# Per-parity storage for the softmax row sums and their reciprocals in a fused layernorm, causal attention and gated FFN kernel

A Trainium2 kernel in raw Bass for eight cores, reviewed for correctness before it was run.

## The reference

~~~python
import numpy as np
import jax
import jax.numpy as jnp
def _softmax(x, axis=-1):
    return jax.nn.softmax(x, axis=axis)
def _gelu(x):
    return jax.nn.gelu(x, approximate=True)
def _silu(x):
    return jax.nn.silu(x)
def _sigmoid(x):
    return jax.nn.sigmoid(x)
def _layernorm(x, axis=-1, eps=1e-5):
    m = jnp.mean(x, axis=axis, keepdims=True)
    v = jnp.var(x, axis=axis, keepdims=True)
    return (x - m) / jnp.sqrt(v + eps)
def _scatter_add(tgt, idx, src, axis=0):
    return tgt.at[idx].add(src)
def _segment_sum(src, seg, n):
    return jax.ops.segment_sum(src, seg, n)
kernel_name = 'mk_recurrent_d1_jaxref_1024_42da5b'
def setup_inputs(seed: int = 0):
    np.random.seed(seed)
    _w = jnp.asarray
    def _L0_attn_setup():
        import jax, jax.numpy as jnp
        import numpy as np
        DIM_IN, DIM_OUT, DIM_INNER = (1024, 1024, 512)
        key = jax.random.key(seed)
        k1, k2, k3, k4 = jax.random.split(key, 4)
        x = jax.random.normal(k1, (4, 2048, DIM_IN), dtype=jnp.float32)
        w_qkv = jax.random.uniform(k2, (DIM_INNER * 3, DIM_IN), dtype=jnp.float32, minval=-1.0, maxval=1.0) / np.sqrt(DIM_IN)
        w_out = jax.random.uniform(k3, (DIM_OUT, DIM_INNER), dtype=jnp.float32, minval=-1.0, maxval=1.0) / np.sqrt(DIM_INNER)
        b_out = jax.random.uniform(k4, (DIM_OUT,), dtype=jnp.float32, minval=-1.0, maxval=1.0) / np.sqrt(DIM_INNER)
        return {'x': x, 'w_qkv': w_qkv, 'w_out': w_out, 'b_out': b_out}
    _L0_attn_in = _L0_attn_setup()
    def _L0_ffn_setup():
        import jax, jax.numpy as jnp
        import numpy as np
        DIM = 1024
        HIDDEN = 3072
        SCALE = 1.0 / 127.0
        def _dequant(w_int, dtype):
            return w_int.astype(dtype) * jnp.asarray(SCALE, dtype)
        key = jax.random.key(seed)
        k_x, k_g, k_u, k_d = jax.random.split(key, 4)
        x = jax.random.normal(k_x, (4, 2048, DIM), dtype=jnp.float32)
        w_gate = jax.random.randint(k_g, (HIDDEN, DIM), -127, 128, dtype=jnp.int32)
        w_up = jax.random.randint(k_u, (HIDDEN, DIM), -127, 128, dtype=jnp.int32)
        w_down = jax.random.randint(k_d, (DIM, HIDDEN), -127, 128, dtype=jnp.int32)
        return {'x': x, 'w_gate': w_gate, 'w_up': w_up, 'w_down': w_down}
    _L0_ffn_in = _L0_ffn_setup()
    _d = {
        "L0_attn_x": _L0_attn_in["x"],
        "L0_attn_w_qkv": _L0_attn_in["w_qkv"],
        "L0_attn_w_out": _L0_attn_in["w_out"],
        "L0_attn_b_out": _L0_attn_in["b_out"],
        "L0_ffn_w_gate": _L0_ffn_in["w_gate"],
        "L0_ffn_w_up": _L0_ffn_in["w_up"],
        "L0_ffn_w_down": _L0_ffn_in["w_down"],
    }
    _x0 = _d["L0_attn_x"]
    _d["L0_attn_x"] = jax.random.normal(jax.random.fold_in(jax.random.key(seed), 1), (8, 2048, 1024), dtype=_x0.dtype)
    del _x0
    return _d
def reference(L0_attn_x, L0_attn_w_qkv, L0_attn_w_out, L0_attn_b_out, L0_ffn_w_gate, L0_ffn_w_up, L0_ffn_w_down):
    def _L0_attn_ref(x, w_qkv, w_out, b_out):
        import jax, jax.numpy as jnp
        import numpy as np
        DIM_IN, DIM_OUT, DIM_INNER = (1024, 1024, 512)
        scale = DIM_INNER ** (-0.5)
        qkv = jnp.einsum('bnd,ed->bne', x, w_qkv)
        q, k, v = jnp.split(qkv, 3, axis=-1)
        sim = jnp.einsum('bid,bjd->bij', q, k) * scale
        n = sim.shape[-1]
        causal = jnp.tril(jnp.ones((n, n), dtype=bool))
        sim = jnp.where(causal[None], sim, -jnp.finfo(sim.dtype).max)
        attn = jax.nn.softmax(sim, axis=-1)
        out = jnp.einsum('bij,bjd->bid', attn, v)
        return jnp.einsum('bnd,od->bno', out, w_out) + b_out
    def _L0_ffn_ref(x, w_gate, w_up, w_down):
        import jax, jax.numpy as jnp
        import numpy as np
        DIM = 1024
        HIDDEN = 3072
        SCALE = 1.0 / 127.0
        def _dequant(w_int, dtype):
            return w_int.astype(dtype) * jnp.asarray(SCALE, dtype)
        wg = _dequant(w_gate, x.dtype)
        wu = _dequant(w_up, x.dtype)
        wd = _dequant(w_down, x.dtype)
        gate = jnp.einsum('bsd,hd->bsh', x, wg)
        up = jnp.einsum('bsd,hd->bsh', x, wu)
        h = jax.nn.silu(gate) * up
        return jnp.einsum('bsh,dh->bsd', h, wd)
    x = L0_attn_x
    xn = _layernorm(x, axis=-1)
    s = _L0_attn_ref(xn, L0_attn_w_qkv, L0_attn_w_out, L0_attn_b_out)
    g = _silu(_L0_ffn_ref(xn, L0_ffn_w_gate, L0_ffn_w_up, L0_ffn_w_down))
    x = x + s * g
    return x
~~~

## The kernel before

This version read memory that it had not written, or went out of bounds:

~~~text
RuntimeError: Attempt to read data for sbuf tensor rsum_55 (id: 18) accessed memory that's uninitialized
~~~

~~~python
import math
import contextlib
import numpy as np
import concourse.bass as bass
import concourse.mybir as mybir
import concourse.bass_utils as _bu
from concourse.bass_utils import run_bass_kernel_spmd
F32 = mybir.dt.float32
FP16 = mybir.dt.float16
I32 = mybir.dt.int32
AF = mybir.ActivationFunctionType
ALU = mybir.AluOpType
AX = mybir.AxisListType
T = 2048
D = 1024
DQ = 512
HID = 3072
NT = T // 128
KD = D // 128
KQ = DQ // 128
EPS = 1e-5
C_ATT = 1.0 / math.sqrt(DQ)
C127 = 1.0 / 127.0
C127SQ = 1.0 / (127.0 * 127.0)
NEG = -1.0e30
SA = 64.0
SP = 16.0
SG = 1.0 / 16.0
SD = 64.0
SH = 1.0 / 512.0
ENGINES = ("sy", "gp", "te", "ve", "se")
A11, A12, A22, S1, S2, S3, S4 = range(7)
LEFT = {1: A11, 2: A12, 3: S4, 4: A22, 5: S1, 6: S2, 7: S3}
B11, B12, B21, B22 = range(4)
T1, T2, T3, N4 = range(4)
RIGHT = {1: ("b", B11), 2: ("b", B21), 3: ("b", B22), 4: ("t", N4),
         5: ("t", T1), 6: ("t", T2), 7: ("t", T3)}
NTB = 4
NCELL = 6
CELL_STEPS = [("g", 1), ("g", 6), ("g", 5), ("u", 1), ("u", 6), ("u", 5), ("g", 2),
              ("g", 3), ("g", 7), ("u", 2), ("u", 3), ("u", 7), ("g", 4), ("u", 4)]
DOWN_STEPS = [1, 6, 5, 2, 7, 3, 4]
NSLOT = NCELL * len(CELL_STEPS) + NCELL * len(DOWN_STEPS)
NGRP = NSLOT // 2
RING = 11
class Queues:
    def __init__(self):
        self.ops = {e: [] for e in ENGINES}
        self.cnt = {}
        self.seen = {e: {} for e in ENGINES}
    def sem(self, name):
        self.cnt[name] = 0
    def wait(self, eng, *toks):
        for tok in toks:
            if tok is None:
                continue
            sem, val = tok
            assert 0 < val <= self.cnt[sem], (eng, tok, self.cnt[sem])
            if self.seen[eng].get(sem, 0) < val:
                self.seen[eng][sem] = val
                self.ops[eng].append(("w", sem, val))
    def op(self, eng, fn, inc=True):
        sem = {"te": "pe", "ve": "ve", "se": "se", "gp": "gp"}[eng]
        self.ops[eng].append(("c", fn, sem if inc else None, 1))
        if not inc:
            return None
        self.cnt[sem] += 1
        return (sem, self.cnt[sem])
    def dma(self, eng, out, in_, sem):
        self.ops[eng].append(("c", lambda e: e.dma_start(out=out, in_=in_), sem, 16))
        self.cnt[sem] += 16
        return (sem, self.cnt[sem])
    def tok(self, sem):
        return (sem, self.cnt[sem])
def build_program():
    nc = bass.Bass("TRN2", target_bir_lowering=False)
    x_d = nc.dram_tensor("x", [T, D], F32, kind="ExternalInput")
    wqkvT_d = nc.dram_tensor("wqkvT", [D, 3 * DQ], F32, kind="ExternalInput")
    woutT_d = nc.dram_tensor("woutT", [DQ, D], F32, kind="ExternalInput")
    brow_d = nc.dram_tensor("brow", [1, D], F32, kind="ExternalInput")
    wprep_d = nc.dram_tensor("wprep", [3 * NCELL, 128, 4, 1024], I32, kind="ExternalInput")
    ident_d = nc.dram_tensor("ident", [128, 128], F32, kind="ExternalInput")
    mask_d = nc.dram_tensor("mask", [128, 128], F32, kind="ExternalInput")
    out_d = nc.dram_tensor("out", [T, D], F32, kind="ExternalOutput")
    sscr_d = nc.dram_tensor("sscr", [T, D], F32)
    xs_d = nc.dram_tensor("xs_scr", [8, 128, 2, 7, 4, 128], FP16)
    wst_d = nc.dram_tensor("wst_scr", [128, NSLOT, 1024], FP16)
    off = [16896]
    def place(name, shape, dtype, at=None):
        nbytes = int(np.prod(shape[1:])) * mybir.dt.size(dtype)
        o = off[0] if at is None else at
        o = (o + 31) // 32 * 32
        t = nc.alloc_sbuf_tensor_at(name, list(shape), dtype, offset=o)
        off[0] = max(off[0], o + nbytes)
        assert off[0] <= 229200, (name, off[0])
        return t.ap()
    ident = place("identf", [128, 128], F32)
    maskt = place("maskt", [128, 128], F32)
    bbc_off = (off[0] + 31) // 32 * 32
    b_bc = place("b_bc", [128, D], F32)
    brow = place("brow_s", [1, D], F32, at=bbc_off)
    ones1 = place("ones1", [1, 128], F32)
    st12 = place("st12", [128, 2, 12], F32)
    mv = place("mv", [128, 2, 2], F32)
    stdv = place("stdv", [128, 2], F32)
    inv = place("inv", [128, 2], F32)
    negmi = place("negmi", [128, 2], F32)
    negmax = place("negmax", [128, 1], F32)
    negcm = place("negcm", [128, 1], F32)
    rsum = place("rsum", [128, 2], F32)
    invr = place("invr", [128, 2], F32)
    epsb = place("epsb", [128, 1], F32)
    base = (off[0] + 31) // 32 * 32
    def at(kb):
        return base + int(kb * 1024)
    xnT = (place("xnT_hi", [128, NT, KD, 128], FP16, at=at(0)),
           place("xnT_lo", [128, NT, KD, 128], FP16, at=at(32)))
    qT = (place("qT_hi", [128, KQ, T], FP16, at=at(64)), place("qT_lo", [128, KQ, T], FP16, at=at(80)))
    kT = (place("kT_hi", [128, KQ, T], FP16, at=at(96)), place("kT_lo", [128, KQ, T], FP16, at=at(112)))
    vtk = (place("v_hi", [128, NT, DQ], FP16, at=at(128)), place("v_lo", [128, NT, DQ], FP16, at=at(144)))
    sfp = place("s_fp", [128, 4, 512], F32, at=at(72))
    ssp = place("s_sp", [128, 2, 4, 512], FP16, at=at(88))
    wvf = place("wvf", [128, KD, DQ], F32, at=at(96))
    wvh = place("wvh", [128, KD, DQ], FP16, at=at(112))
    wvl = place("wvl", [128, KD, DQ], FP16, at=at(120))
    R3 = 160
    xt = place("xt", [128, 2, D], F32, at=at(R3))
    xnsc = place("xnsc", [128, 2, D], F32, at=at(R3 + 8))
    pfull = place("pfull", [128, T], F32, at=at(R3))
    pT = (place("pT_hi", [128, NT, 128], FP16, at=at(R3 + 8)),
          place("pT_lo", [128, NT, 128], FP16, at=at(R3 + 12)))
    wqf = place("wqf", [128, 2, KD, 128], F32, at=at(R3 + 16))
    wqh = place("wqh", [128, 2, KD, 128], FP16, at=at(R3 + 24))
    wql = place("wql", [128, 2, KD, 128], FP16, at=at(R3 + 28))
    wo = (place("wo_hi", [128, KQ, D], FP16, at=at(R3 + 16)),
          place("wo_lo", [128, KQ, D], FP16, at=at(R3 + 24)))
    oaT = [(place(f"oaT_hi{i}", [128, KQ, 128], FP16, at=at(R3 + 33 + 2 * i)),
            place(f"oaT_lo{i}", [128, KQ, 128], FP16, at=at(R3 + 34 + 2 * i))) for i in range(2)]
    stl = [place("stl0", [128, D], F32, at=at(R3 + 37)), place("stl1", [128, D], F32, at=at(60))]
    wof = [place("wof_st", [128, D], F32, at=at(R3 + 37)),
           place("wof_st2", [128, D], F32, at=at(R3 + 33))]
    sbf = place("sbf", [128, KD, 128], F32, at=at(R3 + 33))
    pb = [place(f"pb{i}", [128, 4, 1024], FP16, at=at(28 + 8 * i)) for i in range(2)]
    tbuf = [place(f"tb{i}", [128, 4, 1024], FP16, at=at(44 + 8 * i)) for i in range(2)]
    xs = place("xs", [128, 2, 2, 7, 4, 128], FP16, at=at(0))
    ring_at = [28 + 4 * i for i in range(9)] + [64, 68]
    ring = [place(f"ring{i}", [128, 2, 1024], FP16, at=at(ring_at[i])) for i in range(RING)]
    fh = place("fh", [128, 7, 512], F32, at=at(72))
    g_s1 = place("g_s1", [128, 512], F32, at=at(86))
    g_s15 = place("g_s15", [128, 512], F32, at=at(88))
    g_u2 = place("g_u2", [128, 512], F32, at=at(90))
    g_c11 = place("g_c11", [128, 512], F32, at=at(92))
    u_s1 = place("u_s1", [128, 512], F32, at=at(94))
    hA = (place("hA_hi", [128, 7, 12, 256], FP16, at=at(96)),
          place("hA_lo", [128, 7, 12, 256], FP16, at=at(138)))
    u_s15 = place("u_s15", [128, 512], F32, at=at(180))
    u_u2 = place("u_u2", [128, 512], F32, at=at(182))
    d_s1 = [place(f"d_s1{i}", [128, 512], F32, at=at(184 + 2 * i)) for i in range(2)]
    d_g = [place(f"d_g{i}", [128, 512], F32, at=at(188 + 2 * i)) for i in range(2)]
    sx = [place(f"sx{i}", [128, 2, 512], F32, at=at(192 + 4 * i)) for i in range(2)]
    d_u2 = [fh[:, 3], fh[:, 4]]
    d_s15 = [fh[:, 5], fh[:, 6]]
    ps = nc.alloc_psum_tensor("ps", [128, 4096], F32).ap()
    psA = ps[:, 0:2048]
    psB = ps[:, 2048:3072]
    psC = ps[:, 3072:4096]
    def bank(b):
        return ps[:, b * 512:(b + 1) * 512]
    k = Queues()
    sems = (["pe", "ve", "se", "gp", "dC", "dX0", "dX1", "dWq0", "dWq1", "dWv", "dWo", "dS0", "dS1",
             "dP0", "dP1", "dQ0", "dQ1", "dZ0", "dZ1", "dXS", "dL0", "dL1"]
            + [f"dO{i}" for i in range(8)]
            + [f"rg{i}" for i in range(RING)])
    for s in sems:
        k.sem(s)
    def copy(eng, out, in_, scale=None):
        if eng == "se":
            if scale is None:
                return k.op("se", lambda e: e.activation(out, in_, AF.Copy))
            return k.op("se", lambda e: e.activation(out, in_, AF.Copy, scale=scale))
        return k.op("ve", lambda e: e.tensor_copy(out, in_))
    def tt(out, a, b, op):
        return k.op("ve", lambda e: e.tensor_tensor(out, a, b, op))
    def stt(out, a, sc, b, op0, op1):
        return k.op("ve", lambda e: e.scalar_tensor_tensor(out, a, sc, b, op0, op1))
    def mm(out, lhsT, rhs, start, stop, inc=False, shared=False):
        return k.op("te", lambda e: e.matmul(out, lhsT, rhs, start=start, stop=stop,
                                             skip_group_check=shared), inc=inc)
    def mm_group(out, terms):
        n = len(terms)
        tok = None
        for j, (lhsT, rhs) in enumerate(terms):
            tok = mm(out, lhsT, rhs, j == 0, j == n - 1, inc=(j == n - 1))
        return tok
    def three(a, b):
        return [(a[0], b[0]), (a[0], b[1]), (a[1], b[0])]
    k.dma("sy", ident, ident_d.ap(), "dC")
    k.dma("sy", maskt, mask_d.ap(), "dC")
    t_const = k.dma("sy", brow, brow_d.ap(), "dC")
    k.op("ve", lambda e: e.memset(ones1, 1.0))
    t_ones = k.op("ve", lambda e: e.memset(epsb, EPS))
    k.wait("te", t_const, t_ones)
    for n in range(2):
        t_b = mm(psB[:, n * 512:(n + 1) * 512], ones1, brow[:, n * 512:(n + 1) * 512], True, True, inc=(n == 1))
    k.wait("ve", t_b)
    ve_bbc = copy("ve", b_bc, psB)
    x_r = x_d.ap().rearrange("(i p) d -> i p d", p=128)
    wq_r = wqkvT_d.ap().rearrange("(c p) e -> p c e", p=128)
    order = []
    for z in range(8):
        order += [z, z + 8]
    se_ln = [None] * NT
    xn_evac = [None] * NT
    ps_free = [None] * NT
    pe_tr_half = [None] * NT
    wsplit = [None] * 8
    wuse = [None] * 8
    qk_free = {}
    qk_rr = [0]
    x_tok = [None] * NT
    wq_tok = [None] * 8
    for i in range(2):
        x_tok[i] = k.dma("sy", xt[:, i], x_r[order[i]], f"dX{i}")
    t_wv = k.dma("sy", wvf, wq_r[:, :, 1024:1536], "dWv")
    def wq_load(mi):
        if mi >= 2:
            k.wait("sy", wsplit[mi - 2])
        wq_tok[mi] = k.dma("sy", wqf[:, mi % 2], wq_r[:, :, mi * 128:(mi + 1) * 128], f"dWq{mi % 2}")
    def w_split(mi):
        k.wait("ve", wq_tok[mi])
        if mi >= 2:
            k.wait("ve", wuse[mi - 2])
        t = k.op("ve", lambda e: e.tensor_scalar_mul(wqh[:, mi % 2], wqf[:, mi % 2], SA))
        k.wait("ve", t)
        wsplit[mi] = stt(wql[:, mi % 2], wqf[:, mi % 2], SA, wqh[:, mi % 2], ALU.mult, ALU.subtract)
    def wv_split(lo, hi):
        k.wait("ve", t_wv)
        t = k.op("ve", lambda e: e.tensor_scalar_mul(wvh[:, lo:hi], wvf[:, lo:hi], SA))
        k.wait("ve", t)
        return stt(wvl[:, lo:hi], wvf[:, lo:hi], SA, wvh[:, lo:hi], ALU.mult, ALU.subtract)
    def next_bank():
        b = qk_rr[0] % 4
        qk_rr[0] += 1
        k.wait("te", *qk_free.get(b, ()))
        return b
    def evac_split(b, src, dst_hi, dst_lo, before=()):
        k.wait("se", k.tok("pe"), *before)
        t = copy("se", dst_hi, src)
        k.wait("ve", t, *before)
        qk_free[b] = (tt(dst_lo, src, dst_hi, ALU.subtract),)
    def v_group(hh, tc, ready):
        k.wait("te", ready, t_wvs)
        b = next_bank()
        cols = slice(hh * 256, (hh + 1) * 256)
        terms = []
        for kc in range(KD):
            terms += three([xnT[0][:, tc, kc], xnT[1][:, tc, kc]], [wvh[:, kc, cols], wvl[:, kc, cols]])
        src = bank(b)[:, 0:256]
        mm_group(src, terms)
        evac_split(b, src, vtk[0][:, tc, cols], vtk[1][:, tc, cols])
    def qk_group(mi, n, ready, before=()):
        k.wait("te", ready, wsplit[mi])
        b = next_bank()
        terms = []
        for kc in range(KD):
            terms += three([wqh[:, mi % 2, kc], wql[:, mi % 2, kc]],
                           [xnT[0][:, 4 * n:4 * n + 4, kc], xnT[1][:, 4 * n:4 * n + 4, kc]])
        mm_group(bank(b), terms)
        dst = qT if mi < 4 else kT
        cols = slice(n * 512, (n + 1) * 512)
        evac_split(b, bank(b), dst[0][:, mi % 4, cols], dst[1][:, mi % 4, cols], before)
    wq_load(0)
    wq_load(1)
    def ln_chain(i):
        p = i % 2
        k.wait("ve", x_tok[i])
        k.op("ve", lambda e: e.bn_stats(st12[:, p, 0:6], xt[:, p, 0:512]))
        t = k.op("ve", lambda e: e.bn_stats(st12[:, p, 6:12], xt[:, p, 512:1024]))
        k.wait("ve", t)
        t = k.op("ve", lambda e: e.bn_aggr(mv[:, p], st12[:, p]))
        k.wait("se", t)
        t = k.op("se", lambda e: e.activation(stdv[:, p:p + 1], mv[:, p, 1:2], AF.Sqrt, bias=epsb))
        k.wait("ve", t)
        if i >= 2:
            k.wait("ve", se_ln[i - 2])
        t = k.op("ve", lambda e: e.reciprocal(inv[:, p:p + 1], stdv[:, p:p + 1]))
        k.wait("ve", t)
        t = k.op("ve", lambda e: e.tensor_scalar(negmi[:, p:p + 1], mv[:, p, 0:1], inv[:, p:p + 1], -1.0,
                                                 ALU.mult, ALU.mult))
        k.wait("se", t)
        if i >= 2:
            k.wait("se", pe_tr_half[i - 2][1])
        se_ln[i] = k.op("se", lambda e: e.activation(xnsc[:, p], xt[:, p], AF.Identity,
                                                     bias=negmi[:, p:p + 1], scale=inv[:, p:p + 1]))
        if i + 2 < NT:
            k.wait("sy", se_ln[i])
            x_tok[i + 2] = k.dma("sy", xt[:, p], x_r[order[i + 2]], f"dX{p}")
    spill_tok = [None]
    def xn_evac_even(i):
        j = order[i]
        for half in range(2):
            cs = slice(4 * half, 4 * half + 4)
            src = psC[:, half * 512:(half + 1) * 512].rearrange("p (c n) -> p c n", c=4)
            k.wait("se", pe_tr_half[i][half])
            t = copy("se", xnT[0][:, j, cs], src)
            k.wait("ve", t)
            xn_evac[i] = tt(xnT[1][:, j, cs], src, xnT[0][:, j, cs], ALU.subtract)
    def xn_evac_odd(i):
        j = order[i]
        z = j - 8
        k.wait("se", pe_tr_half[i][1])
        if i >= 2:
            k.wait("se", xn_evac[i - 2], s_done[0])
        t_sb = copy("se", sbf.rearrange("p c n -> p (c n)"), psB)
        ps_free[i] = t_sb
        k.wait("se", t_sb)
        t = copy("se", xnT[0][:, j], sbf)
        k.wait("ve", t_sb, t)
        xn_evac[i] = tt(xnT[1][:, j], sbf, xnT[0][:, j], ALU.subtract)
        lo, hi = psC[:, 0:512], psC[:, 512:1024]
        s21 = sbf[:, 0:4].rearrange("p c n -> p (c n)")
        s22 = sbf[:, 4:8].rearrange("p c n -> p (c n)")
        k.wait("ve", sp_lo[0])
        t1 = tt(sfp[:, 0], s21, s22, ALU.add)
        s_done[0] = tt(sfp[:, 2], lo, s21, ALU.subtract)
        k.wait("ve", t1)
        t2 = tt(sfp[:, 1], sfp[:, 0], lo, ALU.subtract)
        k.wait("ve", t2)
        t4 = tt(sfp[:, 3], hi, sfp[:, 1], ALU.subtract)
        ps_free[i - 1] = t4
        k.wait("se", t4, spill_tok[0])
        t = copy("se", ssp[:, 0], sfp)
        k.wait("ve", t)
        t_lo = tt(ssp[:, 1], sfp, ssp[:, 0], ALU.subtract)
        sp_lo[0] = t_lo
        for hl in range(2):
            k.wait("gp", xn_evac[i - 1])
            k.dma("gp", xs_d.ap()[z, :, hl, 0:2], xnT[hl][:, z].rearrange("p (a c) n -> p a c n", a=2), f"dZ{z % 2}")
            k.wait("gp", xn_evac[i])
            k.dma("gp", xs_d.ap()[z, :, hl, 2], xnT[hl][:, j, 4:8], f"dZ{z % 2}")
            k.wait("gp", t_lo)
            spill_tok[0] = k.dma("gp", xs_d.ap()[z, :, hl, 3:7],
                                 ssp[:, hl].rearrange("p s (c n) -> p s c n", c=4), f"dZ{z % 2}")
    s_done = [None]
    sp_lo = [None]
    ln_chain(0)
    ln_chain(1)
    wv_split(0, 4)
    t_wvs = wv_split(4, 8)
    for i in range(NT):
        k.wait("te", se_ln[i])
        pst = psC if i % 2 == 0 else psB
        if i == 1:
            k.wait("te", ve_bbc)
        if i >= 2:
            k.wait("te", ps_free[i - 2], xn_evac[i - 2])
        halves = []
        for half in range(2):
            for c4 in range(4):
                c = half * 4 + c4
                o = pst[:, c * 128:(c + 1) * 128]
                i_ = xnsc[:, i % 2, c * 128:(c + 1) * 128]
                t = k.op("te", lambda e, o=o, i_=i_: e.transpose(o, i_, ident), inc=(c4 == 3))
            halves.append(t)
        pe_tr_half[i] = halves
        if i == 8 or i == 9:
            qk_group(i - 8, 0, xn_evac[7])
            qk_group(i - 8, 2, xn_evac[7])
        if i >= 2:
            for tc in ([0, 1] if i == 2 else [i - 1]):
                v_group(0, order[tc], xn_evac[tc])
                v_group(1, order[tc], xn_evac[tc])
        if i % 2 == 0:
            xn_evac_even(i)
        else:
            xn_evac_odd(i)
        if i + 2 < NT:
            ln_chain(i + 2)
        if i == 1:
            w_split(0)
            w_split(1)
    for n in (1, 3):
        qk_group(0, n, xn_evac[NT - 1])
        qk_group(1, n, xn_evac[NT - 1])
    v_group(0, order[NT - 1], xn_evac[NT - 1])
    v_group(1, order[NT - 1], xn_evac[NT - 1])
    wuse[0] = wuse[1] = k.tok("pe")
    wq_load(2)
    wq_load(3)
    w_split(2)
    for mi in range(2, 8):
        if mi + 1 < 8:
            w_split(mi + 1)
        for n in range(4):
            qk_group(mi, n, xn_evac[NT - 1], before=(sp_lo[0], spill_tok[0]) if mi < 4 else ())
        wuse[mi] = k.tok("pe")
        if mi + 2 < 8:
            wq_load(mi + 2)
    p1_done = (k.tok("ve"), k.tok("se"))
    pe_qkv = k.tok("pe")
    k.wait("gp", k.tok("dZ0"), k.tok("dZ1"), pe_qkv)
    for pr in range(2):
        xs_tok = k.dma("gp", xs[:, pr], xs_d.ap()[pr], "dXS")
    NUNIT = 3 * NCELL
    st_tok = [None] * NUNIT
    ld_tok = [None] * NUNIT
    def prep_load(u):
        if u >= 2:
            k.wait("gp", st_tok[u - 2])
        ld_tok[u] = k.dma("gp", pb[u % 2], wprep_d.ap()[u], f"dP{u % 2}")
    def prep_slot(u, pr):
        kind, c = u // NCELL, u % NCELL
        if kind == 2:
            return NCELL * len(CELL_STEPS) + NCELL * DOWN_STEPS.index(pr) + c
        return len(CELL_STEPS) * c + CELL_STEPS.index(("gu"[kind], pr))
    def prep_unit(u):
        b, t_ = pb[u % 2], tbuf[u % 2]
        k.wait("ve", ld_tok[u])
        if u >= 2:
            k.wait("ve", st_tok[u - 2])
        a1 = tt(t_[:, T1], b[:, B12], b[:, B11], ALU.subtract)
        tt(t_[:, T3], b[:, B22], b[:, B12], ALU.subtract)
        k.wait("ve", a1)
        a2 = tt(t_[:, T2], b[:, B22], t_[:, T1], ALU.subtract)
        k.wait("ve", a2)
        a4 = tt(t_[:, N4], b[:, B21], t_[:, T2], ALU.subtract)
        k.wait("sy", ld_tok[u], a4)
        for pr in range(1, 8):
            where, j = RIGHT[pr]
            src = (b if where == "b" else t_)[:, j]
            st_tok[u] = k.dma("sy", wst_d.ap()[:, prep_slot(u, pr)], src, f"dQ{u % 2}")
        if u + 2 < NUNIT:
            prep_load(u + 2)
    prep_load(0)
    prep_load(1)
    se_exp = [None] * NT
    pe_sc = [None] * NT
    ve_mask = [None] * NT
    ptr_done = [None] * NT
    inv_ok = [None] * NT
    oa_ok = [None] * NT
    sc_free = {b: p1_done for b in range(4)}
    tr_free = {4: p1_done, 5: p1_done}
    av_free = p1_done
    out_free = p1_done
    stl_sent = [None, None]
    def sc_base(i):
        return 1024 if i < 8 and i % 2 else 0
    def scores(i):
        qi = slice(i * 128, (i + 1) * 128)
        ncols = (i + 1) * 128
        for b in range((ncols + 511) // 512):
            nb = min(512, ncols - b * 512)
            kj = slice(b * 512, b * 512 + nb)
            lo = sc_base(i) + b * 512
            k.wait("te", *sc_free[lo // 512])
            terms = []
            for kc in range(KQ):
                terms += three([qT[0][:, kc, qi], qT[1][:, kc, qi]], [kT[0][:, kc, kj], kT[1][:, kc, kj]])
            pe_sc[i] = mm_group(ps[:, lo:lo + nb], terms)
    def sc_mask(i):
        lo = sc_base(i) + i * 128
        dg = ps[:, lo:lo + 128]
        k.wait("ve", pe_sc[i])
        ve_mask[i] = tt(dg, dg, maskt, ALU.add)
    def softmax(i):
        row = ps[:, sc_base(i):sc_base(i) + (i + 1) * 128]
        k.wait("ve", ve_mask[i])
        if i:
            k.wait("ve", se_exp[i - 1])
        t = k.op("ve", lambda e: e.reduce_max(negmax, row, axis=AX.X, negate=True))
        k.wait("ve", t)
        t = k.op("ve", lambda e: e.tensor_scalar_mul(negcm, negmax, C_ATT / (SA * SA)))
        k.wait("se", t)
        if i:
            k.wait("se", ptr_done[i - 1])
        if i >= 2:
            k.wait("se", inv_ok[i - 2])
        se_exp[i] = k.op("se", lambda e: e.activation(pfull[:, 0:(i + 1) * 128], row, AF.Exp, bias=negcm,
                                                      scale=C_ATT / (SA * SA), accum_out=rsum[:, i % 2:i % 2 + 1]))
        for b in range((i + 4) // 4):
            sc_free[sc_base(i) // 512 + b] = (se_exp[i],)
    scores(0)
    sc_mask(0)
    softmax(0)
    wo_r = woutT_d.ap().rearrange("(c p) o -> p c o", p=128)
    wo_lo = [None] * KQ
    for hw in range(KQ):
        if hw >= 2:
            k.wait("se", wo_lo[hw - 2])
        t = k.dma("se", wof[hw % 2], wo_r[:, hw], "dWo")
        k.wait("se", t, wsplit[7], wuse[7])
        t2 = copy("se", wo[0][:, hw], wof[hw % 2], scale=SD)
        k.wait("ve", t, t2)
        wo_lo[hw] = stt(wo[1][:, hw], wof[hw % 2], SD, wo[0][:, hw], ALU.mult, ALU.subtract)
    ring_tok = [None] * (NTB * NGRP)
    ring_use = [None] * (NTB * NGRP)
    RING_A = 8
    def ring_load(n):
        if n >= NTB * NGRP:
            return
        gi = n % NGRP
        if n >= RING:
            k.wait("sy", ring_use[n - RING])
        elif n >= RING_A:
            k.wait("sy", k.tok("pe"), *stl_sent)
        if n < RING:
            k.wait("sy", st_tok[NUNIT - 1], st_tok[NUNIT - 2])
        ring_tok[n] = k.dma("sy", ring[n % RING], wst_d.ap()[:, 2 * gi:2 * gi + 2], f"rg{n % RING}")
    def turn(i, g, ready):
        b = 4 + g % 2
        k.wait("te", se_exp[i], *tr_free[b])
        jmax = min(4, i + 1 - g * 4)
        for j4 in range(jmax):
            j = g * 4 + j4
            o = bank(b)[:, j4 * 128:(j4 + 1) * 128]
            i_ = pfull[:, j * 128:(j + 1) * 128]
            t = k.op("te", lambda e, o=o, i_=i_: e.transpose(o, i_, ident), inc=(j4 == jmax - 1))
        ptr_done[i] = t
        src = bank(b).rearrange("p (c n) -> p c n", c=4)[:, 0:jmax]
        gs = slice(g * 4, g * 4 + jmax)
        k.wait("se", t)
        t2 = copy("se", pT[0][:, gs], src, scale=SP)
        k.wait("ve", t2)
        done = stt(pT[1][:, gs], src, SP, pT[0][:, gs], ALU.mult, ALU.subtract)
        tr_free[b] = (done,)
        ready.append(done)
    def values(i, ready):
        nonlocal av_free
        k.wait("te", *av_free)
        for j in range(i + 1):
            if j % 4 == 0:
                k.wait("te", ready[j // 4])
            for m in range(KQ):
                o = bank(6)[:, m * 128:(m + 1) * 128]
                ds = slice(m * 128, (m + 1) * 128)
                for q, (va, pa) in enumerate(three([vtk[0][:, j, ds], vtk[1][:, j, ds]],
                                                   [pT[0][:, j], pT[1][:, j]])):
                    fin = j == i and q == 2
                    t = mm(o, va, pa, j == 0 and m == 0 and q == 0, fin, inc=fin and m == KQ - 1, shared=True)
        hi, lo = oaT[i % 2]
        hi, lo = (x.rearrange("p c n -> p (c n)") for x in (hi, lo))
        k.wait("se", t, wo_lo[KQ - 1])
        t = copy("se", hi, bank(6), scale=SG)
        k.wait("ve", t)
        oa_ok[i] = stt(lo, bank(6), SG, hi, ALU.mult, ALU.subtract)
        av_free = (oa_ok[i],)
    def project(i, n2):
        nonlocal out_free
        cols = slice(n2 * 512, (n2 + 1) * 512)
        oa = oaT[i % 2]
        k.wait("te", oa_ok[i], *out_free)
        terms = []
        for kc in range(KQ):
            terms += three([oa[0][:, kc], oa[1][:, kc]], [wo[0][:, kc, cols], wo[1][:, kc, cols]])
        t = mm_group(bank(7), terms)
        k.wait("ve", t, inv_ok[i], stl_sent[i % 2])
        t = stt(stl[i % 2][:, cols], bank(7), invr[:, i % 2:i % 2 + 1], b_bc[:, cols], ALU.mult, ALU.add)
        out_free = (t,)
        if n2 == 1:
            k.wait("sy", t)
            stl_sent[i % 2] = k.dma("sy", sscr_d.ap()[i * 128:(i + 1) * 128], stl[i % 2], f"dS{i % 2}")
    extra = {10, 11, 12, 13}
    unit = 0
    for i in range(NT):
        if i + 1 < NT:
            scores(i + 1)
            sc_mask(i + 1)
        ready = []
        ngr = (i + 4) // 4
        for g in range(min(2, ngr)):
            turn(i, g, ready)
        if i:
            project(i - 1, 0)
        for g in range(2, ngr):
            turn(i, g, ready)
        iv = invr[:, i % 2:i % 2 + 1]
        k.wait("ve", se_exp[i])
        t = k.op("ve", lambda e, iv=iv: e.reciprocal(iv, rsum[:, i % 2:i % 2 + 1]))
        k.wait("ve", t)
        inv_ok[i] = k.op("ve", lambda e, iv=iv: e.tensor_scalar_mul(iv, iv, 1.0 / (SA * SP * SG * SD)))
        if i + 1 < NT:
            softmax(i + 1)
        values(i, ready)
        if i:
            project(i - 1, 1)
        for _ in range(0 if i == 0 or i == 15 else 2 if i in extra else 1):
            prep_unit(unit)
            unit += 1
        if i == NT - 2:
            assert unit == NUNIT
            for n in range(RING_A):
                ring_load(n)
    project(NT - 1, 0)
    project(NT - 1, 1)
    for n in range(RING_A, RING):
        ring_load(n)
    free = {0: sc_free[0][0], 1: sc_free[1][0], 2: sc_free[2][0], 3: sc_free[3][0], 4: tr_free[4][0],
            5: tr_free[5][0], 6: av_free[0], 7: out_free[0]}
    se_att = k.tok("se")
    ve_att = k.tok("ve")
    pe_att = k.tok("pe")
    k.wait("se", pe_att, ve_att)
    k.wait("ve", pe_att, se_att)
    GB = {"g": (0, 1, 2), "u": (3, 4, 5)}
    DB = {1: (6, 7), 2: (6, 7), 6: (1, 4), 7: (1, 4), 4: (1, 4), 5: (2, 5), 3: (2, 5)}
    slot_no = [0]
    d_busy = {}
    h_ready = {}
    pe_down = None
    se_u2g = None
    def product(tb, kind, pr):
        b = GB[kind][{1: 0, 2: 0, 6: 1, 7: 1, 4: 1, 5: 2, 3: 2}[pr]]
        n, s = divmod(slot_no[0], 2)
        slot_no[0] += 1
        k.wait("te", ring_tok[n], xs_tok, free[b])
        c = LEFT[pr]
        for hp in range(2):
            o = bank(b)[:, hp * 256:(hp + 1) * 256]
            for kc in range(4):
                w = ring[n % RING][:, s, hp * 512 + kc * 128: hp * 512 + (kc + 1) * 128]
                for hl in range(2):
                    fin = hp == 1 and kc == 3 and hl == 1
                    t = mm(o, w, xs[:, :, hl, c, kc], pr in (1, 6, 5) and hp == 0 and kc == 0 and hl == 0,
                           fin, inc=fin, shared=True)
        if s == 1:
            ring_use[n] = t
            ring_load(n + RING)
        return t
    def tail_ops(c, tk):
        t_s1 = [None]
        def s12():
            k.wait("ve", tk["h21"], *d_busy.get("f34", ()))
            t = tt(fh[:, S1], u_s1, fh[:, A22], ALU.add)
            k.wait("ve", t, tk["h11"])
            t_s1[0] = tt(fh[:, S2], fh[:, S1], fh[:, A11], ALU.subtract)
        def s34():
            k.wait("ve", *d_busy.get("f56", ()))
            tk["s3"] = tt(fh[:, S3], fh[:, A11], u_s1, ALU.subtract)
            k.wait("ve", t_s1[0], tk["h12"])
            tk["s4"] = tt(fh[:, S4], fh[:, A12], fh[:, S2], ALU.subtract)
        def dst(hl, lo, hi):
            return hA[hl][:, lo:hi, 2 * c:2 * c + 2].rearrange("p s a n -> p s (a n)")
        def hi_a():
            k.wait("se", pe_down, tk["h22"], tk["h11"], tk["h12"])
            tk["ha"] = copy("se", dst(0, 0, 3), fh[:, 0:3])
        def hi_s():
            k.wait("se", tk["s4"])
            tk["hs"] = copy("se", dst(0, 3, 7), fh[:, 3:7])
        def lo_a():
            k.wait("ve", tk["ha"])
            tk["la"] = h_ready[(c, "a")] = tt(dst(1, 0, 3), fh[:, 0:3], dst(0, 0, 3), ALU.subtract)
        def lo_s():
            k.wait("ve", tk["hs"])
            h_ready[(c, "s")] = tt(dst(1, 3, 7), fh[:, 3:7], dst(0, 3, 7), ALU.subtract)
        return {0: [s12], 1: [s34, hi_a], 2: [lo_a, hi_s], 3: [lo_s]}
    def silu(out, in_, scale):
        return k.op("se", lambda e: e.activation(out, in_, AF.Silu, scale=scale))
    def cell(tb, c, tail, prev):
        tk = {}
        for idx, (kind, pr) in enumerate(CELL_STEPS):
            t = product(tb, kind, pr)
            a, b, g = (bank(x) for x in GB[kind])
            if kind == "g":
                if pr == 1:
                    k.wait("se", t, prev.get("c21g"))
                    tk["s1g"] = copy("se", g_s1, a)
                    free[0] = tk["s1g"]
                elif pr == 6:
                    k.wait("ve", t, tk["s1g"], prev.get("h12"))
                    free[1] = tk["u2g"] = tt(g_u2, b, g_s1, ALU.add)
                elif pr == 5:
                    k.wait("ve", t, tk["s1g"], prev.get("h22"))
                    free[2] = tk["s15g"] = tt(g_s15, g, g_s1, ALU.add)
                elif pr == 2:
                    k.wait("se", t, prev.get("h21"))
                    free[0] = tk["sg11"] = silu(g_c11, a, C127)
                elif pr == 3:
                    k.wait("ve", t, tk["u2g"])
                    free[2] = x = tt(g_u2, g, g_u2, ALU.add)
                    k.wait("se", x)
                    tk["sg12"] = silu(g_u2, g_u2, C127)
                elif pr == 7:
                    k.wait("ve", t, tk["s15g"])
                    free[1] = x = tt(g_s15, b, g_s15, ALU.add)
                    k.wait("se", x)
                    tk["sg22"] = silu(g_s15, g_s15, C127)
                else:
                    k.wait("ve", t, tk["h11"])
                    free[1] = tk["c21g"] = tt(g_c11, b, g_s1, ALU.add)
                    k.wait("se", tk["c21g"])
                    tk["sg21"] = silu(g_c11, g_c11, C127)
            else:
                if pr == 1:
                    k.wait("se", t, prev.get("s3"))
                    free[3] = tk["s1u"] = copy("se", u_s1, a)
                elif pr == 6:
                    k.wait("ve", t, tk["s1u"])
                    free[4] = tk["u2u"] = tt(u_u2, b, u_s1, ALU.add)
                elif pr == 5:
                    k.wait("ve", t, tk["s1u"])
                    free[5] = tk["s15u"] = tt(u_s15, g, u_s1, ALU.add)
                elif pr == 2:
                    k.wait("ve", t, tk["sg11"], prev.get("ha"), prev.get("la"))
                    free[3] = tk["h11"] = stt(fh[:, A11], a, SH, g_c11, ALU.mult, ALU.mult)
                elif pr == 3:
                    k.wait("ve", t, tk["u2u"])
                    free[5] = x = tt(fh[:, A12], g, u_u2, ALU.add)
                    k.wait("ve", x, tk["sg12"])
                    tk["h12"] = stt(fh[:, A12], fh[:, A12], SH, g_u2, ALU.mult, ALU.mult)
                elif pr == 7:
                    k.wait("ve", t, tk["s15u"])
                    free[4] = x = tt(fh[:, A22], b, u_s15, ALU.add)
                    k.wait("ve", x, tk["sg22"])
                    tk["h22"] = stt(fh[:, A22], fh[:, A22], SH, g_s15, ALU.mult, ALU.mult)
                else:
                    k.wait("ve", t)
                    free[4] = x = tt(u_s1, b, u_s1, ALU.add)
                    k.wait("ve", x, tk["sg21"])
                    tk["h21"] = stt(u_s1, u_s1, SH, g_c11, ALU.mult, ALU.mult)
            for fn in tail.get(idx, ()):
                fn()
        return tk
    x_q = x_d.ap().rearrange("(i p) (b n) -> i b p n", p=128, b=2)
    s_q = sscr_d.ap().rearrange("(i p) (b n) -> i b p n", p=128, b=2)
    o_q = out_d.ap().rearrange("(i p) (b n) -> i b p n", p=128, b=2)
    blk_no = [0]
    sx_tok = {}
    sx_use = {}
    o_tok = {}
    all_blk = []
    for tb in range(NTB):
        for (ha, hb) in ((0, 0), (1, 1), (0, 1), (1, 0)):
            for j in range(2):
                all_blk.append((2 * tb + j + 8 * ha, hb))
    def sx_load(n):
        if n >= len(all_blk):
            return
        ti, hb = all_blk[n]
        if n >= 2:
            k.wait("gp", sx_use[n - 2])
        k.wait("gp", *s_all)
        k.dma("gp", sx[n % 2][:, 0], s_q[ti, hb], f"dL{n % 2}")
        sx_tok[n] = k.dma("gp", sx[n % 2][:, 1], x_q[ti, hb], f"dL{n % 2}")
    s_all = (k.tok("dS0"), k.tok("dS1"))
    sx_load(0)
    sx_load(1)
    def finish_block(buf, t_g):
        n = blk_no[0]
        blk_no[0] += 1
        ti, hb = all_blk[n]
        k.wait("ve", t_g, sx_tok[n])
        t = tt(buf, buf, sx[n % 2][:, 0], ALU.mult)
        k.wait("ve", t)
        sx_use[n] = t = tt(buf, buf, sx[n % 2][:, 1], ALU.add)
        k.wait("gp", t)
        o_tok[n] = k.dma("gp", o_q[ti, hb], buf, f"dO{n % 8}")
        sx_load(n + 2)
        return o_tok[n]
    SC = C127SQ / SH
    def down(tb, tail):
        nonlocal pe_down
        tk = {}
        for idx, pr in enumerate(DOWN_STEPS):
            banks = DB[pr]
            fresh = pr in (1, 6, 5)
            c = LEFT[pr]
            for u in range(NCELL):
                n, s = divmod(slot_no[0], 2)
                slot_no[0] += 1
                k.wait("te", ring_tok[n], free[banks[0]], free[banks[1]],
                       h_ready[(u, "a" if c < 3 else "s")])
                for hp in range(2):
                    w = ring[n % RING][:, s, hp * 512:(hp + 1) * 512]
                    for j in range(2):
                        for hl in range(2):
                            first = fresh and u == 0 and hp == 0 and hl == 0
                            fin = u == NCELL - 1 and hp == 1 and hl == 1
                            last = j == 1 and hl == 1 and hp == 1
                            t = mm(bank(banks[j]), hA[hl][:, c, 2 * u + hp, j * 128:(j + 1) * 128], w,
                                   first, fin, inc=last, shared=True)
                if s == 1:
                    ring_use[n] = t
                    ring_load(n + RING)
                if idx == 0 and u in tail:
                    for fn in tail[u]:
                        fn()
            for j in range(2):
                b = bank(banks[j])
                if pr == 1:
                    k.wait("se", t, d_busy.get(("s1", j)))
                    free[banks[j]] = tk["s1", j] = copy("se", d_s1[j], b)
                elif pr == 6:
                    k.wait("ve", t, tk["s1", j], h_ready[(NCELL - 1, "s")])
                    free[banks[j]] = tk["u2", j] = tt(d_u2[j], b, d_s1[j], ALU.add)
                elif pr == 5:
                    k.wait("ve", t, tk["s1", j])
                    free[banks[j]] = tk["s15", j] = tt(d_s15[j], b, d_s1[j], ALU.add)
                elif pr == 2:
                    k.wait("se", t, d_busy.get(("g", j)))
                    free[banks[j]] = x = silu(d_g[j], b, SC)
                    d_busy["g", j] = finish_block(d_g[j], x)
                else:
                    buf, prevt = {7: (d_s15[j], tk.get(("s15", j))), 3: (d_u2[j], tk.get(("u2", j))),
                                  4: (d_s1[j], tk.get(("s1", j)))}[pr]
                    k.wait("ve", t, prevt)
                    free[banks[j]] = x = tt(buf, b, buf if pr != 4 else d_s1[j], ALU.add)
                    k.wait("se", x)
                    x = silu(buf, buf, SC)
                    tk["o", pr, j] = finish_block(buf, x)
        d_busy["s1", 0] = tk["o", 4, 0]
        d_busy["s1", 1] = tk["o", 4, 1]
        d_busy["f34"] = (tk["o", 3, 0], tk["o", 3, 1])
        d_busy["f56"] = (tk["o", 7, 0], tk["o", 7, 1])
        pe_down = k.tok("pe")
    prev = {}
    for tb in range(NTB):
        tail = {}
        prev = {}
        for c in range(NCELL):
            prev = cell(tb, c, tail, prev)
            tail = tail_ops(c, prev)
        pe_cells = k.tok("pe")
        if tb + 1 < NTB:
            k.wait("gp", pe_cells)
            for pr in range(2):
                t_xs = k.dma("gp", xs[:, pr], xs_d.ap()[2 * (tb + 1) + pr], "dXS")
        down(tb, tail)
        if tb + 1 < NTB:
            xs_tok = t_xs
    for s in sems:
        if s.startswith("d") or s.startswith("rg"):
            k.wait("sy", k.tok(s))
    with contextlib.ExitStack() as stack:
        sem_objs = {s: stack.enter_context(nc.semaphore(s)) for s in k.cnt}
        block = stack.enter_context(nc.Block())
        def body(eng_name):
            def run(eng):
                for item in k.ops[eng_name]:
                    if item[0] == "w":
                        eng.wait_ge(sem_objs[item[1]], item[2])
                    else:
                        _, fn, inc, amt = item
                        ins = fn(eng)
                        if inc is not None:
                            ins.then_inc(sem_objs[inc], amt)
            return run
        block.sync(body("sy"))
        block.gpsimd(body("gp"))
        block.tensor(body("te"))
        block.vector(body("ve"))
        block.scalar(body("se"))
    return nc
_PROG_CACHE = {}
def _lay_gu(w):
    a = w.T.reshape(2, 4, 128, 2, NCELL, 2, 128)
    a = a.transpose(4, 2, 0, 3, 5, 1, 6)
    return a.reshape(NCELL, 128, 4, 1024)
def _lay_d(w):
    a = w.T.reshape(2, NCELL, 2, 128, 2, 512)
    a = a.transpose(1, 3, 0, 4, 2, 5)
    return a.reshape(NCELL, 128, 4, 1024)
def kernel(L0_attn_x, L0_attn_w_qkv, L0_attn_w_out, L0_attn_b_out,
           L0_ffn_w_gate, L0_ffn_w_up, L0_ffn_w_down):
    x = np.ascontiguousarray(np.asarray(L0_attn_x, dtype=np.float32))
    wqkvT = np.ascontiguousarray(np.asarray(L0_attn_w_qkv, dtype=np.float32).T)
    woutT = np.ascontiguousarray(np.asarray(L0_attn_w_out, dtype=np.float32).T)
    brow = np.ascontiguousarray(np.asarray(L0_attn_b_out, dtype=np.float32).reshape(1, D))
    wprep = np.ascontiguousarray(np.concatenate([
        _lay_gu(np.asarray(L0_ffn_w_gate, dtype=np.int32)),
        _lay_gu(np.asarray(L0_ffn_w_up, dtype=np.int32)),
        _lay_d(np.asarray(L0_ffn_w_down, dtype=np.int32))], axis=0))
    ident = np.eye(128, dtype=np.float32)
    mask = np.where(np.arange(128)[None, :] > np.arange(128)[:, None],
                    np.float32(NEG), np.float32(0.0)).astype(np.float32)
    if "p" not in _PROG_CACHE:
        _PROG_CACHE["p"] = build_program()
    nc = _PROG_CACHE["p"]
    in_maps = []
    for c in range(8):
        in_maps.append({
            "x": np.ascontiguousarray(x[c]),
            "wqkvT": wqkvT, "woutT": woutT, "brow": brow, "wprep": wprep,
            "ident": ident, "mask": mask,
        })
    res = run_bass_kernel_spmd(nc, in_maps, core_ids=list(range(8)))
    return np.stack([res.results[c]["out"] for c in range(8)], axis=0)
~~~

## The change

The attention phase keeps the softmax row sum and its scaled reciprocal for two query tiles at a time, so that tile i+1 can be exponentiated while tile i is still being projected. Each was one [128, 2] tensor addressed by column; each is now a list of two [128, 1] tensors chosen by the parity of the tile index. The exponential accumulates into `rsum[i % 2]`, the Vector engine inverts and rescales it into `invr[i % 2]`, and the projection applies that as a per-partition scalar. With separate tensors, each parity's storage has its own name.

~~~diff
--- before.py
+++ after.py
@@ -106,10 +106,10 @@
     inv = place("inv", [128, 2], F32)
     negmi = place("negmi", [128, 2], F32)
     negmax = place("negmax", [128, 1], F32)
     negcm = place("negcm", [128, 1], F32)
-    rsum = place("rsum", [128, 2], F32)
-    invr = place("invr", [128, 2], F32)
+    rsum = [place(f"rsum{i}", [128, 1], F32) for i in range(2)]
+    invr = [place(f"invr{i}", [128, 1], F32) for i in range(2)]
     epsb = place("epsb", [128, 1], F32)
     base = (off[0] + 31) // 32 * 32
     def at(kb):
         return base + int(kb * 1024)
@@ -476,9 +476,9 @@
             k.wait("se", ptr_done[i - 1])
         if i >= 2:
             k.wait("se", inv_ok[i - 2])
         se_exp[i] = k.op("se", lambda e: e.activation(pfull[:, 0:(i + 1) * 128], row, AF.Exp, bias=negcm,
-                                                      scale=C_ATT / (SA * SA), accum_out=rsum[:, i % 2:i % 2 + 1]))
+                                                      scale=C_ATT / (SA * SA), accum_out=rsum[i % 2]))
         for b in range((i + 4) // 4):
             sc_free[sc_base(i) // 512 + b] = (se_exp[i],)
     scores(0)
     sc_mask(0)
@@ -554,9 +554,9 @@
         for kc in range(KQ):
             terms += three([oa[0][:, kc], oa[1][:, kc]], [wo[0][:, kc, cols], wo[1][:, kc, cols]])
         t = mm_group(bank(7), terms)
         k.wait("ve", t, inv_ok[i], stl_sent[i % 2])
-        t = stt(stl[i % 2][:, cols], bank(7), invr[:, i % 2:i % 2 + 1], b_bc[:, cols], ALU.mult, ALU.add)
+        t = stt(stl[i % 2][:, cols], bank(7), invr[i % 2], b_bc[:, cols], ALU.mult, ALU.add)
         out_free = (t,)
         if n2 == 1:
             k.wait("sy", t)
             stl_sent[i % 2] = k.dma("sy", sscr_d.ap()[i * 128:(i + 1) * 128], stl[i % 2], f"dS{i % 2}")
@@ -573,11 +573,11 @@
         if i:
             project(i - 1, 0)
         for g in range(2, ngr):
             turn(i, g, ready)
-        iv = invr[:, i % 2:i % 2 + 1]
+        iv = invr[i % 2]
         k.wait("ve", se_exp[i])
-        t = k.op("ve", lambda e, iv=iv: e.reciprocal(iv, rsum[:, i % 2:i % 2 + 1]))
+        t = k.op("ve", lambda e, iv=iv: e.reciprocal(iv, rsum[i % 2]))
         k.wait("ve", t)
         inv_ok[i] = k.op("ve", lambda e, iv=iv: e.tensor_scalar_mul(iv, iv, 1.0 / (SA * SP * SG * SD)))
         if i + 1 < NT:
             softmax(i + 1)
~~~

## The check

The check is the build for the chip, then a run in the instruction-level simulator with its race detector on. The run must end, and the outputs must be finite and agree with the reference within bounds. The ways it can end:

A. it passes
B. a data race: two accesses to the same memory (SBUF, PSUM or DRAM) that nothing orders, a PSUM bank conflict among them
C. a semaphore race: a wait that different increments can meet, or an increment or clear that is not ordered with a wait and can change what the wait sees
D. deadlock or hang: instructions wait on each other for ever, whether the build finds the cycle, the simulator stops, or the run times out
E. NaN or inf turns up in an output or on the way
F. wrong values: finite, but they differ from the reference by more than the check allows
G. a read of memory that was never written or still holds another tile's data, or an access out of bounds
H. the build refuses the kernel: no space, an operand or instruction that the hardware rules do not allow, or a check of the builder such as low-precision accumulation
I. the chip stops the program with an error

## The review, before the run

**Allocation.** `place` rounds every start up to 32 bytes. Four 4-byte tensors replace two 8-byte ones, so `base` moves from 22912 to 22976. The furthest tensors are `stl0` and `wof_st` at 197 KiB plus 4 KiB, ending at 22976 + 205824 = 228800. That is below the asserted 229200. `rsum1` occupies bytes 22848 to 22851 of each partition and nothing else is placed there.

**Row-sum writer.** `softmax(i)` is a function, so the `i` in its lambda is that call's parameter. `accum_out=rsum[i % 2]` therefore resolves correctly: tile 0 writes `rsum0`, tile 1 writes `rsum1`. Reuse two tiles later is guarded by `k.wait("se", inv_ok[i - 2])`.

**Scaled-reciprocal reader.** `project` calls `stt(..., invr[i % 2], ...)`. The argument is evaluated at the call, so it is correct. It waits on `inv_ok[i]`. `invr[p]` is next overwritten at tile i+2. By then `project(i, 1)` is already earlier in the Vector queue, and later waits on its products cover it.

**Row-sum reader: the least trusted place.** The line is
`t = k.op("ve", lambda e, iv=iv: e.reciprocal(iv, rsum[i % 2]))`.
`k.op` only stores the lambda. It runs much later, when `body(eng_name)` replays `k.ops` inside the `Block`. `iv` is bound by default argument, but `i` is not. This lambda is written in the body of `build_program`, so `i` is that function's local.

After `for i in range(NT)` ends, `i` is 15. No later statement at that level rebinds it: the remaining loops use `n`, `tb`, `ha`, `hb`, `j`, `c`, `pr` and `s`, and the helpers have their own parameters. All sixteen reciprocals are therefore emitted as `reciprocal(invr[0 or 1], rsum[1])`.

Trip 0:
- The only exponential so far is `softmax(0)`, which wrote `rsum0`.
- `k.wait("ve", se_exp[0])` passes, and the Vector engine reads `rsum1`.
- `softmax(1)` is queued after this reciprocal. Its exponential waits for the `negcm` multiply, a Vector instruction behind the reciprocal, so `rsum1` cannot have been written yet.

The read hits never-written bytes. The old version had the same late binding: `rsum[:, i % 2:i % 2 + 1]` always became column 1, which was unwritten on trip 0. That matches the reported error on `rsum`. Splitting the tensor renames the unwritten bytes and leaves the index bound too late. The cure is `lambda e, iv=iv, rs=rsum[i % 2]: e.reciprocal(iv, rs)`.

If memory had happened to hold something finite, even tiles after tile 0 would still be normalised by another tile's row sum, giving wrong values. The uninitialised read comes first.

**Other deferred lambdas.** The transposes bind `o=o, i_=i_`. `copy`, `tt`, `stt`, `mm`, `silu`, `w_split`, `wv_split` and `ln_chain` capture call-local names. The rescale after the reciprocal uses only the bound `iv`. This is the one lambda with a loose loop variable.

**Everything before this point.** Layernorm, the QKV products and the spill are unchanged apart from the 64-byte shift, `softmax(0)` apart from that and its `accum_out` tensor, and the earlier version reached the `rsum` read. No semaphore count changes, because no operation or wait was added or removed. A deadlock or semaphore race introduced by this edit is not plausible. The new scalars are [128, 1] fp32 starting at partition 0, a legal per-partition operand.

Chances: A 2%, B 1%, C 0.5%, D 0.5%, E 1%, F 2%, G 92%, H 0.5%, I 0.5%.

Forecast: G

## The result

The version read memory that it had not written, or went out of bounds.

~~~text
RuntimeError: Attempt to read data for sbuf tensor rsum1_56 (id: 19) accessed memory that's uninitialized
~~~

## The repair

A later version passed the same check. Against the failing version:

~~~diff
--- before.py
+++ after.py
@@ -574,9 +574,9 @@
             project(i - 1, 0)
         for g in range(2, ngr):
             turn(i, g, ready)
-        iv = invr[i % 2]
+        iv, rs = invr[i % 2], rsum[i % 2]
         k.wait("ve", se_exp[i])
-        t = k.op("ve", lambda e, iv=iv: e.reciprocal(iv, rsum[i % 2]))
+        t = k.op("ve", lambda e, iv=iv, rs=rs: e.reciprocal(iv, rs))
         k.wait("ve", t)
         inv_ok[i] = k.op("ve", lambda e, iv=iv: e.tensor_scalar_mul(iv, iv, 1.0 / (SA * SP * SG * SD)))
         if i + 1 < NT:
~~~

## Why

The fault is one deferred lambda in the main attention loop:

`t = k.op("ve", lambda e, iv=iv: e.reciprocal(iv, rsum[i % 2]))`

`k.op` does not call this function. It appends it to `self.ops[eng]`, and the `run` function that `body(eng_name)` returns calls `fn(eng)` only after the whole program has been queued. The destination is fixed at queue time by the default argument `iv=iv`. The index in `rsum[i % 2]` is not: it is looked up when the lambda finally runs.

The lambda stands directly in `build_program`, so `i` is that function's local. `for i in range(NT)` with `NT = 2048 // 128 = 16` leaves it at 15, and no later statement at that level assigns it again. Since 15 % 2 = 1, all sixteen reciprocals are emitted with `rsum[1]` as input, while their outputs still alternate correctly between `invr[0]` and `invr[1]`.

Order of events for trip 0:

1. `softmax(0)`, queued before the loop, has its exponential write `rsum[0]`. Its index is right, because the `i` there is the parameter of that call.
2. The Vector engine has already waited for a later `se` count in `turn(0, 0, ready)`, so `k.wait("ve", se_exp[0])` adds no instruction here; it executes the reciprocal on `rsum[1]`.
3. `softmax(1)`, the first writer of `rsum[1]`, is queued after the reciprocal. Its exponential waits for the `negcm` multiply, which stands behind the reciprocal in the Vector queue.

So `rsum1` has no writer yet, and the simulator stops with `sbuf tensor rsum1_56 (id: 19) accessed memory that's uninitialized`. The tensor's name is itself evidence, since a correct trip 0 would have read `rsum0`. The earlier message about `rsum_55` fits the same cause: there `rsum[:, i % 2:i % 2 + 1]` also resolved to column 1, unwritten on trip 0. Splitting one tensor into two changed the name in the message and left the late lookup in place.

The repair evaluates `rs = rsum[i % 2]` during the trip and binds it with `rs=rs`. Trip 0 then reads `rsum[0]`, which `se_exp[0]` has written, and each later trip reads its own parity. This is a cure and not a silencing. A memset of `rsum1` would have quieted the message and left even tiles with the wrong divisor; that variant was not run. The shown repair passed the same check, which also compares the values.

The rest of the failing version's change has no part in the fault. The `accum_out=rsum[i % 2]` index sits in a function with its own `i`. `invr[i % 2]` in `project` is evaluated at the call. The repair keeps the split tensors, so the evidence does not show whether the original two-column `rsum` with the same binding would have passed; nothing in the code speaks against it (not run).

## On a chip

Yes, by the code: the wrong operand is in the emitted instruction itself. Tile 0 would be scaled by the reciprocal of whatever `rsum1` held, and tiles 2, 4, up to 14 by the reciprocal of the row sum of the tile before, with no wait left hanging to reveal it. No chip run is shown.

## The review in hindsight

The review named the line, the mechanism and the tensor, and forecast G. The deciding step was to ask when the stored lambda runs, followed by checking that nothing after the loop rebinds `i`: "All sixteen reciprocals are therefore emitted as `reciprocal(invr[0 or 1], rsum[1])`."

It then closed the remaining gap by showing that `rsum1` cannot have been written on trip 0, because `softmax(1)` is queued behind the reciprocal on the Vector engine. It also put the earlier `rsum` message down to the same binding, so the split could be seen to leave the cause alone. Its proposed cure has the same effect as the repair that passed.

## What to carry to other kernels

Where a builder queues lambdas and replays them later, list every free name in each lambda and ask what it holds at replay time. A loop variable's value must be fixed when the lambda is queued, for example by a default argument or as a helper's parameter that the helper does not rebind (a loop inside the helper has the same trap), and binding the output while leaving the input's index free is easy to overlook. When an edit reshapes the storage named in an uninitialised-read message, work out which slot is read on the first trip and who wrote it. If the reader's index is wrong, new storage does not correct it, and may do no more than change the name in the message.
